# A change to a kernel

A Trainium2 kernel in raw Bass. Each change is traced through the code before it is run; then its result is given, and at the end why.

## The inputs

From the reference program:

~~~python
kernel_name = 'mk_gnn_preln_d2_gnn_r8_2a121a'
~~~

The reference program's inputs, by name, type and shape:

~~~text
x: float32 [1250, 512]
src: int32 [40000]
dst: int32 [40000]
edge_attr_64: float32 [40000, 64]
edge_weight: float32 [40000]
L0_gnn_W1: float32 [1088, 512]
L0_gnn_b1: float32 [512]
L0_gnn_W2: float32 [512, 512]
L0_gnn_b2: float32 [512]
L0_gnn_W3: float32 [1024, 512]
L0_gnn_b3: float32 [512]
L0_gnn_W4: float32 [512, 512]
L0_gnn_b4: float32 [512]
L0_gnn_gamma: float32 [512]
L0_gnn_beta: float32 [512]
L1_gnn_U: float32 [512, 64]
L1_gnn_s: float32 [64]
L1_gnn_Vt: float32 [64, 512]
L1_gnn_bias: float32 [512]
~~~

## The kernel

This version passes the check below. Parts that the changes do not touch are left out, as marked.

~~~python
import concourse.bass as bass
from concourse import mybir
from concourse.alu_op_type import AluOpType as ALU
from contextlib import ExitStack
F32 = mybir.dt.float32
F32R = mybir.dt.float32r
I32 = mybir.dt.int32
ACT = mybir.ActivationFunctionType
AX = mybir.AxisListType
P = 128
H = 512
KC = H // P
N = 1250
NCH = -(-N // P)
NP = NCH * P
NTAIL = N - (NCH - 1) * P
E = 40000
SUB = 4
G = SUB * P
NG = -(-E // G)
FULL = E // G
ETAIL = E - FULL * G
ED = 64
R = 64
WIN = 32
# ... lines 26 to 35 left out
class At:
    def __init__(self, reg, const):
        self.reg, self.const = reg, const
    def __add__(self, n):
        return At(self.reg, self.const + n)
    def val(self, mult=1, add=0):
        c = self.const * mult + add
        return c if self.reg is None else self.reg * (2 * SUB * mult) + c
    def group(self, mult=1, add=0):
        c = self.const // SUB * mult + add
        return c if self.reg is None else self.reg * (2 * mult) + c
    def pair(self, mult, add=0):
        c = self.const // (2 * SUB) * mult + add
        return c if self.reg is None else self.reg * mult + c
    @property
    def j(self):
        return self.const % SUB
    @property
    def par(self):
        return self.const // SUB % 2
    def has(self, n):
        return self.reg is not None or 0 <= self.const < n
def slots(eng, first, head, tail, last, step):
    for s in range(first, head):
        step(At(None, s))
    with eng.Fori(head // (2 * SUB), tail // (2 * SUB)) as i:
        for k in range(2 * SUB):
            step(At(i, k))
    for s in range(tail, last):
        step(At(None, s))
# ... lines 66 to 72 left out
def phase(nc, wide_i, narrow, general):
    def both(engine, e):
        span = e.value_load(wide_i[0:1, 0:1], min_val=0, max_val=NP)
        with e.If(span < WIN):
# ... lines 77 to 121 left out
class Line:
    def __init__(self, sem):
        self.sem, self.n = sem, 0
    def inc(self, ins, by=1):
        ins.then_inc(self.sem, by)
        self.n += by
        return self.n
def gnn_two_layers(nc, x, src_idx, dst_rows, src_cols, dst_cols, eaT, ew_cols, W1, b1, W2, b2, W3, b3, W4, b4,
                   gamma, beta, U, sv, Vt, bias, out):
    ctx = ExitStack()
    names = set()
    def sem(name):
        assert name not in names
        names.add(name)
        return ctx.enter_context(nc.semaphore(name))
# ... lines 137 to 147 left out
    def row_bcast(ap, n, parts):
        return ap.rearrange("(a n) -> a n", a=1).to_broadcast([parts, n])
    A_d = dram("A_tab", (NP, H))
# ... lines 151 to 153 left out
    agg_d = dram("agg_tab", (NP, H))
    Sh_d = dram("Sh_tab", (NP, R))
    Sl_d = dram("Sl_tab", (NP, R))
    win_d = dram("win_tab", (NG, 2))
    with ctx:
        pst, sb, _ = scope()
        ctx.enter_context(pst)
        ident = sb("ident", [P, P])
        iota_w = sb("iota_w", [P, WIN])
        iota_p = sb("iota_p", [P, 1])
        base_b = sb("base_b", [P, NG, 2])
# ... lines 165 to 170 stand in the diff
        W4raw, W4l = twice(sb, "W4l", [P, KC, H])
        q_w3 = [sem(f"q_w3_{i}") for i in range(3)]
# ... lines 173 to 180 stand in the diff
            link(e.tensor_tensor(t, r, r, ALU.mult))
            link(e.tensor_tensor(t, t, var, ALU.mult))
            link(e.tensor_scalar(t, t, -0.5, 1.5, ALU.mult, ALU.add))
            link(e.tensor_tensor(r, r, t, ALU.mult))
        st, sb1, ps1 = scope()
        with st:
            xs = sb1("xs", [P, NCH, H])
            hs = sb1("hs", [P, NCH, H])
            w1h = sb1("w1h", [P, 2 * KC, H], F32R)
# ... lines 190 to 196 stand in the diff
            mx = sb1("mx", [NG, 1])
            iota_i = sb1("iota_i", [P, WIN], I32)
            iop_i = sb1("iop_i", [P, 1], I32)
            stats = sb1("stats", [P, NCH, 6])
            mv = sb1("mv", [P, NCH, 2])
            var = sb1("var", [P, NCH])
            lnv = sb1("lnv", [P, NCH])
            rstd = sb1("rstd", [P, NCH])
            nmr = sb1("nmr", [P, NCH])
            tmp = sb1("tmp", [P, NCH])
            ta = [sb1(f"ta{i}", [P, H]) for i in range(2)]
            tb = [sb1(f"tb{i}", [P, H]) for i in range(2)]
            tbh = [sb1(f"tbh{i}", [P, H], F32R) for i in range(2)]
            tbl = [sb1(f"tbl{i}", [P, H], F32R) for i in range(2)]
            zero = sb1("zero", [P, NCH * H // ZERO_DMAS])
            pT = [ps1(f"pT{i}") for i in range(2)]
            pA = [ps1(f"pA{i}") for i in range(2)]
            pB = [ps1(f"pB{i}") for i in range(2)]
            q_x = [sem(f"q_x{i}") for i in range(2)]
            q_dst = sem("q_dst")
# ... lines 217 to 222 stand in the diff
            q_h = sem("q_h")
            c_g = Line(sem("c_g"))
            c_v = Line(sem("c_v"))
            c_a = sem("c_a")
            c_hT = sem("c_hT")
            c_tr = sem("c_tr")
            c_hi = sem("c_hi")
            c_lo = sem("c_lo")
            c_A = sem("c_A")
            c_B = sem("c_B")
# ... lines 233 to 239 stand in the diff
                    i = c % 2
                    if c == 0:
                        e.wait_ge(q_b1, 16)
                    e.wait_ge(c_B, c + 1)
                    if c >= 2:
                        e.wait_ge(q_st[i], 48 * (c // 2))
                    e.tensor_tensor(tb[i][:], pB[i][:, :], b1b[:], ALU.add).then_inc(c_tb, 1)
# ... lines 247 to 249 left out
                    e.tensor_tensor(tbl[i][:], tb[i][:], tbh[i][:], ALU.subtract).then_inc(c_tb, 1)
# ... lines 251 to 264 left out
                def _(e):
                    def link(ins):
                        c_v.inc(ins)
                        e.wait_ge(c_v.sem, c_v.n)
                    def later():
                        e.wait_ge(c_v.sem, c_v.n)
                    def variances(i):
                        c0, c1 = BATCH[i]
                        e.wait_ge(q_x[i], (16, 32)[i])
                        for c in range(c0, c1):
                            c_v.inc(e.bn_stats(stats[:, c, :], xs[:, c, :]))
                        later()
                        for c in range(c0, c1):
                            c_v.inc(e.bn_aggr(mv[:, c, :], stats[:, c, :]))
                        later()
                        link(e.tensor_scalar(var[:, c0:c1], mv[:, c0:c1, 1], LN_EPS, None, ALU.add))
                        v["var", i] = c_v.n
                    def scales(i):
# ... lines 283 to 287 left out
                        v["rstd", i] = c_v.n
                    def split_w1(i):
# ... lines 290 to 292 left out
                        link(e.tensor_tensor(w1l[:, k, :], w1raw[:, k, :], w1h[:, k, :], ALU.subtract))
                        v["w1", i] = c_v.n
                    def windows():
                        e.wait_ge(q_dst, 32)
                        c_v.inc(e.tensor_reduce(win[:, 0:1], dsti[:, :], AX.X, ALU.min))
                        link(e.tensor_reduce(mx[:], dsti[:, :], AX.X, ALU.max))
                        link(e.tensor_scalar(win[:, 0:1], win[:, 0:1], float(NP - WIN), None, ALU.min))
                        link(e.tensor_tensor(win[:, 1:2], mx[:], win[:, 0:1], ALU.subtract))
                        v["win"] = c_v.n
                        c_v.inc(e.tensor_copy(dcol[:], dcoli[:]))
                    def iotas():
                        e.wait_ge(c_g.sem, 3)
                        c_v.inc(e.tensor_copy(iota_w[:], iota_i[:]))
# ... lines 306 to 330 stand in the diff
                    scales(0)
                    split_w1(0)
                    for c in range(NCH):
                        i = c % 2
                        e.wait_ge(c_hi, c + 1)
                        e.tensor_tensor(nTl[:, :, c * P:(c + 1) * P], pT[i][:, :].rearrange("p (k n) -> p k n", k=KC),
                                        nTh[:, :, c * P:(c + 1) * P], ALU.subtract).then_inc(c_lo, 1)
# ... lines 338 to 342 left out
                @blk.gpsimd
                def _(e):
                    c_g.inc(e.memset(ident[:], 0.0))
                    c_g.inc(e.iota(iota_i[:], pattern=[[1, WIN]], base=0, channel_multiplier=0))
                    c_g.inc(e.iota(iop_i[:], pattern=[[0, 1]], base=0, channel_multiplier=1))
# ... lines 348 to 354 stand in the diff
                    for c in range(NCH):
                        for i in range(2):
                            c0, c1 = BATCH[i]
                            if c == max(c0 - 1, 0):
                                e.wait_ge(c_v.sem, v["var", i])
# ... lines 360 to 362 left out
                            if c == c0:
                                e.wait_ge(c_v.sem, v["rstd", i])
                        e.activation(hs[:, c, :], xs[:, c, :], ACT.Relu, bias=nmr[:, c:c + 1],
# ... lines 366 to 371 left out
                def _(e):
                    e.wait_ge(c_g.sem, 4)
                    def tables(c):
# ... lines 375 to 379 left out
                        for half, bank, done in ((0, pA[i], c_A), (1, pB[i], c_B)):
                            n = 0
                            if c == 0:
                                e.wait_ge(c_v.sem, v["w1", half])
                            for k in range(KC):
                                for a, w in ((nTh, w1h), (nTl, w1h), (nTh, w1l)):
                                    last = e.matmul(bank[:, :], a[:, k, c * P:(c + 1) * P], w[:, half * KC + k, :],
# ... lines 387 to 389 left out
                    for c in range(NCH):
# ... lines 391 to 393 left out
                        for k in range(KC):
                            last = e.transpose(pT[c % 2][:, k * P:(k + 1) * P], hs[:, c, k * P:(k + 1) * P], ident[:])
# ... lines 396 to 400 left out
                def _(e):
# ... lines 402 to 407 left out
                    w1_half(0)
                    w1_half(1)
                    e.dma_start(b1b[:], row_bcast(b1, H, P)).then_inc(q_b1, 16)
                    e.dma_start(xs[:, half:NCH - 1, :], xv[:, half:NCH - 1, :]).then_inc(q_x[1], 16)
                    e.wait_ge(c_pad, 1)
# ... lines 413 to 422 stand in the diff
                        i = c % 2
                        rows = slice(c * P, (c + 1) * P)
                        e.wait_ge(c_ta, c + 1)
                        e.dma_start(A_d[rows, :], ta[i][:]).then_inc(q_st[i], 16)
                        e.wait_ge(c_tb, 3 * c + 3)
                        e.dma_start(Bh_d[rows, :], tbh[i][:].bitcast(F32)).then_inc(q_st[i], 16)
                        e.dma_start(Bl_d[rows, :], tbl[i][:].bitcast(F32)).then_inc(q_st[i], 16)
                    for c in range(NCH):
                        store_tables(c)
                        if c == 1:
                            e.wait_ge(c_v.sem, v["zero"])
                            for i in range(ZERO_DMAS):
                                e.dma_start(agg_d[i * NP // ZERO_DMAS:(i + 1) * NP // ZERO_DMAS, :]
                                            .rearrange("(p c) n -> p (c n)", p=P), zero[:]).then_inc(q_h, 16)
                        if c == 3:
                            e.wait_ge(c_v.sem, v["win"])
                            e.dma_start(win_d, win[:]).then_inc(q_win, 16)
                            e.wait_ge(q_win, 16)
                            e.dma_start(base_b[:].rearrange("p g a -> p (g a)"),
                                        row_bcast(win_d.rearrange("g a -> (g a)"), 2 * NG, P)).then_inc(q_winb, 16)
# ... lines 443 to 448 left out
                        if c == 7:
                            e.wait_ge(c_hT, half)
                            e.dma_start(h_d[0:half * P, :].rearrange("(c p) n -> p c n", p=P), hs[:, 0:half, :])\
                             .then_inc(q_h, 16)
                        if c == 8:
# ... lines 454 to 459 stand in the diff
        with est:
            narrow, general = Work(), Work()
            edge_narrow(narrow, scope, sem, locals())
            edge_general(general, scope, sem, locals())
            phase(nc, wide_i, narrow, general)
        xst, sb, _ = scope()
        with xst:
            x1 = sb("x1", [P, NCH, H])
# ... lines 468 to 475 stand in the diff
    DVE_PRE = 4
# ... lines 477 to 484 stand in the diff
    FIRST, LOOP0 = -PREP_AHEAD[0], 16
    LOOP1 = 4 * FULL - 16
    LAST = 4 * NG + SEG_LAG + 2
    PRES = 4 * NG
    MSGS = 4 * FULL + 1
    assert (LOOP1 - LOOP0) % 8 == 0 and G * FULL + ETAIL == E and 0 < ETAIL <= P
    st, sb, ps = scope()
    with st:
        xg = [sb(f"xg{i}", [P, SUB, H]) for i in range(2)]
        idx = [sb(f"idx{i}", [P, SUB], I32) for i in range(2)]
        ea = [sb(f"ea{i}", [P, G]) for i in range(2)]
        db = [sb(f"db{i}", [64, G], I32) for i in range(2)]
        M1 = [sb(f"M1_{i}", [P, G], F32R) for i in range(2)]
        M2 = [sb(f"M2_{i}", [P, G], F32R) for i in range(2)]
        hTh = [sb(f"hTh{i}", [P, KC, G], F32R) for i in range(2)]
        hTl = [sb(f"hTl{i}", [P, KC, G], F32R) for i in range(2)]
        rp = [sb(f"rp{i}", [P, G]) for i in range(2)]
        rm = [sb(f"rm{i}", [P, H]) for i in range(2)]
# ... lines 503 to 509 stand in the diff
        q_in = [sem(f"e_in{i}") for i in range(2)]
        q_win = [sem(f"e_win{i}") for i in range(2)]
        q_ix = [sem(f"e_ix{i}") for i in range(2)]
        q_ga = [sem(f"e_ga{i}") for i in range(2)]
        q_acc = sem("e_acc")
        s_go = sem("e_go")
        s_prep = sem("e_prep")
        s_oh = sem("e_oh")
        s_pre = sem("e_pre")
        s_msg = sem("e_msg")
        s_seg = sem("e_seg")
        a_pre = sem("a_pre")
# ... lines 522 to 528 stand in the diff
        def wait(e, s, val):
            if not (isinstance(val, int) and val < 1):
                e.wait_ge(s, val)
        @work.on("sync")
        def _(e):
            def loads(u):
                p, n = u.par, ETAIL if tail(u) else G
                wait(e, q_ga[p], u.pair(64, 0))
                e.dma_start(idx[p][:], src_idx[bass.ds(u.group(), 1), :, :].rearrange("a p s -> (a p) s"))\
                 .then_inc(q_ix[p], 16)
                wait(e, s_prep, u.group(4, -4))
                for a, b in HALF:
                    e.dma_start(ea[p][a:b, 0:n], eaT[:, bass.ds(u.group(G), n)]).then_inc(q_in[p], 16)
                e.dma_start(db[p][:, 0:n], dst_rows[bass.ds(u.group(), 1), 0:n].to_broadcast([64, n]))\
                 .then_inc(q_in[p], 16)
                b = e.value_load(base_i[0:1, bass.ds(u.group(), 1)], min_val=0, max_val=NP - WIN)
                wait(e, s_pre, u.val(1, -4))
                e.dma_start(eaW1[p][0:32, :].bitcast(F32), Bh_d[bass.ds(b, WIN), :]).then_inc(q_win[p], 16)
                e.dma_start(eaW1[p][32:64, :].bitcast(F32), Bl_d[bass.ds(b, WIN), :]).then_inc(q_win[p], 16)
            loads(At(None, 0))
            loads(At(None, 4))
            with e.Fori(1, FULL // 2) as i:
# ... lines 551 to 586 stand in the diff
                    e.wait_ge(q_win[p], u.pair(32, 32))
                    e.wait_ge(s_prep, u.group(4, 4))
                for t in range(SUB if w == G else 1):
                    r = min(P, w)
                    e.matmul(bank[:, t * P:t * P + r], xg[p][0:r, t, j * P:(j + 1) * P], ident[0:r, 0:r],
                             start=t == 0, stop=False, is_transpose=True, skip_group_check=True)
                e.matmul(bank[:, 0:w], eaW1[p][:, j * P:(j + 1) * P], M1[p][:, 0:w], start=False, stop=False,
                         skip_group_check=True)
                e.matmul(bank[:, 0:w], eaW2[:, j * P:(j + 1) * P], M2[p][:, 0:w], start=False, stop=True,
# ... lines 596 to 617 stand in the diff
                                 start=True, stop=True)
                m.then_inc(s_seg, 1)
            def step(s):
                if (s + PRE_AHEAD).has(PRES):
                    pre(s + PRE_AHEAD)
                if s.has(MSGS):
                    msg(s)
# ... lines 625 to 630 stand in the diff
            def pre_chain(u, k):
# ... lines 632 to 638 stand in the diff
                    e.wait_ge(v_sq, u.val(1, 1))
                    e.activation(t, t, ACT.Ln, bias=1.0, scale=0.5 / (SQ * SQ)).then_inc(a_pre, 1)
                elif k == 3:
                    e.wait_ge(a_pre, u.val(3, 2))
                    e.activation(t, t, ACT.Exp, scale=-1.0).then_inc(a_pre, 1)
            def msg_chain(m, k):
                r = ETAIL if tail(m) else P
                t = rm[m.const % 2][0:r, :]
                if k == 0:
                    wait(e, v_msg, m.val(1, -1))
                    e.wait_ge(s_msg, m.val(1, 1))
                    e.activation(t, bm[m.j][0:r, :], ACT.Exp).then_inc(a_msg, 1)
                    return
                e.wait_ge(a_msg, m.val(4, k))
                if k == 1:
                    e.activation(t, t, ACT.Square, bias=SQ, scale=SQ).then_inc(a_msg, 1)
                elif k == 2:
                    e.activation(t, t, ACT.Ln, bias=0.5, scale=0.5 / (SQ * SQ)).then_inc(a_msg, 1)
                else:
                    e.activation(t, t, ACT.Exp, scale=-1.0).then_inc(a_msg, 1)
            def step(s):
                u, m = s + PRE_AHEAD, s + -ACT_MSG
                for pre, k in ((1, 0), (0, 0), (0, 1), (1, 2), (0, 2), (1, 3), (0, 3)):
                    if pre and u.has(PRES):
                        pre_chain(u, k)
                    if not pre and m.has(MSGS):
# ... lines 665 to 667 left out
        def _(e):
            def prep(u, k):
                p, n, gs = u.par, ETAIL if tail(u) else G, bass.ds(u.group(), 1)
                if k == 0:
                    e.wait_ge(q_in[p], u.pair(48, 48))
                    wait(e, s_pre, u.val(1, -4))
                    e.tensor_copy(M2[p][:, 0:n], ea[p][:, 0:n]).then_inc(s_prep, 1)
                elif k == 1:
                    e.tensor_copy(M1[p][64:128, 0:n], ea[p][64:128, 0:n]).then_inc(s_prep, 1)
                elif k == 2:
                    e.tensor_scalar(M1[p][0:64, 0:n], db[p][:, 0:n], base_b[0:64, gs, 0], iota_p[0:64, :],
                                    ALU.subtract, ALU.is_equal).then_inc(s_prep, 1)
                else:
                    e.wait_ge(s_prep, u.group(4, 1))
# ... lines 682 to 690 stand in the diff
                e.wait_ge(a_pre, u.val(3, 1))
                e.scalar_tensor_tensor(t, t, 2.0 * SQ, t, ALU.add, ALU.mult).then_inc(v_sq, 1)
            def pre(u, k):
                w, p, j = ETAIL if tail(u) else G, u.par, u.j
# ... lines 695 to 718 stand in the diff
                    square(v)
                if u.has(PRES):
# ... lines 721 to 739 stand in the diff
    A_d, Bh_d, Bl_d, agg_d, eaT, src_cols, dst_cols, W1, W2, b2, dcol, ident, row_bcast = (
        k[n] for n in ("A_d", "Bh_d", "Bl_d", "agg_d", "eaT", "src_cols", "dst_cols", "W1", "W2", "b2", "dcol",
                       "ident", "row_bcast"))
    st, sb, ps = scope()
    with st:
        idx_all = sb("g_idx_all", [P, 2, NG * SUB], I32)
        idx = sb("g_idx", [P, 2], I32)
# ... lines 747 to 751 left out
        b2b = sb("g_b2b", [P, H])
# ... lines 753 to 757 left out
        oh = sb("g_oh", [P, NP])
# ... lines 759 to 766 left out
        def mish():
            act = lambda e: e.activation
            return [("scalar", 1, one(act, rho[:], xa[:], ACT.Exp)),
                    ("scalar", 1, one(act, rho[:], rho[:], ACT.Square, bias=SQ, scale=SQ)),
                    ("scalar", 1, one(act, rho[:], rho[:], ACT.Ln, bias=0.5, scale=0.5 / (SQ * SQ))),
                    ("scalar", 1, one(act, rho[:], rho[:], ACT.Exp, scale=-1.0)),
                    ("vector", 1, one(lambda e: e.scalar_tensor_tensor, t[:], rho[:], 1.0, xa[:], ALU.subtract, ALU.mult))]
# ... lines 774 to 781 left out
        def subtile(i, r):
            def copy_idx(e, s):
                e.tensor_copy(idx[:], idx_all[:, :, bass.ds(i, 1)].rearrange("p a b -> p (a b)")).then_inc(s, 1)
            def gather(e, s):
                for dst, tab, col in ((xa[0:r, :], A_d, 0), (xb[0:r, 0, :], Bh_d, 1), (xb[0:r, 1, :], Bl_d, 1)):
                    e.indirect_dma_start(out=dst, out_offset=None, in_=tab, in_offset=bass.IndirectOffsetOnAxis(
                        ap=idx[0:r, col:col + 1], axis=0)).then_inc(s, 16)
            def load_ea(e, s):
                e.dma_start(ea[:, 0:r], eaT[:, bass.ds(i * P, r)]).then_inc(s, 16)
            def transposes(e, s):
                for c in range(KC):
                    last = e.transpose(pT[:, c * P:(c + 1) * P], t[:, c * P:(c + 1) * P], ident[:])
# ... lines 794 to 798 left out
            def products(half):
                def step(e, s):
                    for n in range(NCH // 2):
                        c = half * (NCH // 2) + n
                        last = e.matmul(pa[n][:, :], oh[0:r, c * P:(c + 1) * P], t[0:r, :], start=True, stop=True)
                    last.then_inc(s, 1)
                return step
            def adds(half):
                def step(e, s):
                    for n in range(NCH // 2):
                        c = half * (NCH // 2) + n
                        e.tensor_tensor(agg[:, c, :], agg[:, c, :], pa[n][:, :], ALU.add).then_inc(s, 1)
                return step
            tt = lambda e: e.tensor_tensor
            return [("vector", 1, copy_idx),
# ... lines 814 to 816 left out
                    ("vector", 1, one(tt, xa[0:r, :], xa[0:r, :], xb[0:r, 0, :], ALU.add)),
                    ("vector", 1, one(tt, xa[0:r, :], xa[0:r, :], xb[0:r, 1, :], ALU.add)),
                    ("vector", 1, one(tt, xa[0:r, :], xa[0:r, :], px[0:r, :], ALU.add)),
# ... lines 820 to 823 left out
                    ("vector", 1, one(tt, xa[:], px[:, :], b2b[:], ALU.add)),
                    *mish(),
                    ("vector", 1, one(lambda e: e.tensor_scalar, oh[:], iota_n[:], dcol[:, bass.ds(i, 1)], None, ALU.is_equal)),
                    ("tensor", 1, products(0)), ("vector", NCH // 2, adds(0)),
                    ("tensor", 1, products(1)), ("vector", NCH // 2, adds(1))]
        def program(engine, e):
# ... lines 830 to 832 left out
            with e.Fori(0, SUB * FULL) as i:
                chain.run(engine, e, subtile(i, P), i)
            chain.done(subtile(0, P), SUB * FULL)
            chain.run(engine, e, subtile(SUB * FULL, ETAIL))
            chain.done(subtile(0, P))
        @work.on("sync")
        def _(e):
# ... lines 840 to 843 left out
            e.dma_start(b2b[:], row_bcast(b2, H, P)).then_inc(q_k, 16)
            program("sync", e)
            e.wait_ge(chain.s, chain.n)
            e.dma_start(agg_d.rearrange("(c p) n -> p c n", p=P), agg[:]).then_inc(q_agg, 16)
# ... lines 848 to 860 left out
def node_phase(nc, scope, sem, k):
    ident, nTh, nTl, x1, W3raw, W3l, W4raw, W4l, q_w3 = (
        k[n] for n in ("ident", "nTh", "nTl", "x1", "W3raw", "W3l", "W4raw", "W4l", "q_w3"))
    x, h_d, agg_d, b3, b4 = (k[n] for n in ("x", "h_d", "agg_d", "b3", "b4"))
    gamma, beta, U, sv, Sh_d, Sl_d, row_bcast, newton = (
# ... lines 866 to 868 left out
    st, sb, ps = scope()
    with st:
# ... lines 871 to 938 left out
        with nc.Block() as blk:
            @blk.sync
            def _(e):
                def rows(tab, b, n):
                    return tab[first(b) * P:(first(b) + n) * P, :].rearrange("(c p) n -> p c n", p=P)
                def load_ag(b):
# ... lines 945 to 947 left out
                    e.dma_start(ag[:, 0:n, :], rows(agg_d, b, n)).then_inc(q_ag[b], 16)
# ... lines 949 to 972 left out
                e.dma_start(b4b[:], row_bcast(b4, H, P)).then_inc(q_c, 16)
                e.dma_start(gab[:], row_bcast(gamma, H, P)).then_inc(q_c, 16)
                e.dma_start(beb[:], row_bcast(beta, H, P)).then_inc(q_c, 16)
                e.dma_start(svb[:], row_bcast(sv, R, P)).then_inc(q_c, 16)
# ... lines 977 to 990 left out
            def _(e):
                e.wait_ge(q_c, 6 * 16)
                for b in range(NB):
                    e.wait_ge(q_h[b], 16)
                    for c in range(len(BLK[b])):
                        e.tensor_tensor(HB[b][:, c, :], HB[b][:, c, :], b4b[:], ALU.add).then_inc(s_hb, 1)
                    e.wait_ge(q_x[b], 16 if b < NB - 1 else 32)
                    for c in range(len(BLK[b])):
                        r = NTAIL if first(b) + c == NCH - 1 else P
                        e.tensor_tensor(XB[b][0:r, c, :], XB[b][0:r, c, :], beb[0:r, :], ALU.add).then_inc(s_xb, 1)
            @blk.scalar
            def _(e):
# ... lines 1003 to 1015 left out
                def chain(b, fs):
                    w = len(BLK[b]) * P
                    for f in fs:
# ... lines 1019 to 1023 left out
                        e.activation(t, t, ACT.Square, bias=SQ, scale=SQ).then_inc(s_rho, 1)
                        e.wait_ge(s_rho, 4 * i + 2)
                        e.activation(t, t, ACT.Ln, bias=0.5, scale=0.5 / (SQ * SQ)).then_inc(s_rho, 1)
# ... lines 1027 to 1067 left out
            def _(e):
# ... lines 1069 to 1076 left out
                def lo_agg(b):
                    for i, c in enumerate(BLK[b]):
                        e.wait_ge(s_ah, c + 1)
                        e.tensor_tensor(aTl[:, :, i * P:(i + 1) * P], pt[c % 2][:, :].rearrange("p (k n) -> p k n", k=KC),
                                        aTh[:, :, i * P:(i + 1) * P], ALU.subtract).then_inc(s_al, 1)
                def load_x(b, f):
# ... lines 1083 to 1086 left out
                    e.tensor_scalar(xf[i % 2][:, 0:w], pu[i % 2][:, 0:w], b3c[:, f:f + 1], None, ALU.add).then_inc(s_xf, 1)
                def mish(b, f):
# ... lines 1089 to 1097 left out
                    e.tensor_tensor(lo, t, hi, ALU.subtract).then_inc(s_xf, 1)
# ... lines 1099 to 1102 left out
                def norm(i, n):
                    for j in range(n):
                        (link if j == n - 1 else lambda ins: None)(e.bn_aggr(mv[:, j, :], stats[:, j, :]))
                    e.tensor_scalar(var[:, 0:n], mv[:, 0:n, 1], LN_EPS, None, ALU.add).then_inc(s_var, 1)
                    e.wait_ge(s_r, 2 * i + 2)
                    newton(e, link, var[:, 0:n], rstd[:, 0:n], tmp[:, 0:n])
                def add_out(b):
                    n = len(BLK[b])
                    for j, c in enumerate(BLK[b]):
                        e.wait_ge(s_o, c + 1)
                        e.wait_ge(s_hb, c + 1)
                        e.tensor_tensor(x1[:, c, :], po[c % 2][:, :], HB[b][:, j, :], ALU.add).then_inc(s_ln, 1)
# ... lines 1115 to 1140 left out
                def store_S(b):
                    for c in BLK[b]:
# ... lines 1143 to 1150 left out
                        e.tensor_tensor(Sl[i][:], Ss[i][:], Sh[i][:], ALU.subtract).then_inc(s_Sv, 1)
                def lo_w(i, raw, hi, lo, sign):
                    if i:
                        e.wait_ge(s_wh, i)
                    e.scalar_tensor_tensor(lo, raw, sign, hi, ALU.mult, ALU.subtract).then_inc(s_wl, 1)
# ... lines 1156 to 1271 left out
def conv_phase(nc, scope, sem, k):
    x1, row_bcast, wide_i = (k[n] for n in ("x1", "row_bcast", "wide_i"))
    src_cols, ew_cols, Vt, bias, out = (k[n] for n in ("src_cols", "ew_cols", "Vt", "bias", "out"))
    st, sb, ps = scope()
    with st:
# ... lines 1277 to 1298 left out
        def prelude(engine, e):
            if engine == "sync":
# ... lines 1301 to 1304 left out
                e.dma_start(bib[:], row_bcast(bias, H, P)).then_inc(q_v, 16)
            elif engine == "gpsimd":
                e.iota(iota_ni[:], pattern=[[1, NP]], base=0, channel_multiplier=0).then_inc(s_c, 1)
            elif engine == "vector":
# ... lines 1309 to 1319 left out
                e.tensor_tensor(ew2[:, :, 0], ewc[:], ew2[:, :, 1], ALU.subtract).then_inc(s_c, 1)
# ... lines 1321 to 1325 left out
        with nc.Block() as blk:
# ... lines 1327 to 1336 left out
            def _(e):
# ... lines 1338 to 1340 left out
                for c in range(NCH):
                    r, t = min(P, N - c * P), res[c % 2]
                    e.wait_ge(s_f, c + 1)
                    e.tensor_tensor(t[0:r, :], pf[c % 2][0:r, :], bib[0:r, :], ALU.add).then_inc(s_r, 1)
                    e.wait_ge(s_r, 2 * c + 1)
                    e.scalar_tensor_tensor(x1[0:r, c, :], t[0:r, :], 0.0, x1[0:r, c, :], ALU.max, ALU.add).then_inc(s_r, 1)
# ... lines 1347 to 1362 left out
def conv_narrow(work, scope, sem, k, c):
    iota_p, base_b, base_i, Sh_d, Sl_d, dst_rows = (
# ... lines 1365 to 1368 left out
    st, sb, ps = scope()
    with st:
# ... lines 1371 to 1388 left out
        def tail(u):
            return u.reg is None and u.const >= 4 * FULL
        def wait(e, s, val):
            if not (isinstance(val, int) and val < 1):
                e.wait_ge(s, val)
# ... lines 1394 to 1402 left out
        def _(e):
            prelude("sync", e)
            def loads(u):
                p, n = u.par, ETAIL if tail(u) else G
                wait(e, s_oT, u.group(1, -1))
# ... lines 1408 to 1410 left out
                wait(e, s_g, u.group(1, -1))
                e.dma_start(Sw[p][0:32, :].bitcast(F32), Sh_d[bass.ds(b, WIN), :]).then_inc(q_w[p], 16)
                e.dma_start(Sw[p][32:64, :].bitcast(F32), Sl_d[bass.ds(b, WIN), :]).then_inc(q_w[p], 16)
# ... lines 1414 to 1418 left out
        def _(e):
            def step(u):
                if tail(u):
                    return
                for i, j in enumerate(range(BY_ACT, SUB)):
                    wait(e, s_sa, u.group(4, i - 5))
                    e.activation(d2[2 * u.par + i][:], iota_n[:, 0:NPAIR], ACT.Square, bias=nscol[:, bass.ds(u.val(1, j), 1)])\
                     .then_inc(s_sa, 1)
                for i, j in enumerate(range(BY_ACT, SUB)):
                    e.wait_ge(s_sa, u.group(4, i + 1))
                    wait(e, s_sc, u.val(1, j + 1 - SUB))
                    e.activation(so[j][:], d2[2 * u.par + i][:], ACT.Relu, bias=1.0, scale=-1.0).then_inc(s_sa, 1)
# ... lines 1431 to 1433 left out
        def _(e):
            prelude("vector", e)
            def oneT(u):
                p, n = u.par, ETAIL if tail(u) else G
                e.wait_ge(q_in[p], u.pair(16, 16))
                wait(e, s_g, u.group(1, -1))
                e.tensor_scalar(oT[p][:, 0:n], db[p][:, 0:n], base_b[0:64, bass.ds(u.group(), 1), 0], iota_p[0:64, :],
                                ALU.subtract, ALU.is_equal).then_inc(s_oT, 1)
            def weigh(u):
                p, n, r = u.par, 1 if tail(u) else SUB, ETAIL if tail(u) else P
                e.wait_ge(s_g, u.group(1, 1))
                wait(e, s_lo, u.group(1, -1))
# ... lines 1446 to 1448 left out
            def hi(u):
                p, n, r = u.par, 1 if tail(u) else SUB, ETAIL if tail(u) else P
                e.wait_ge(s_gw, u.group(1, 1))
                wait(e, s_sc, u.val(1, -4))
                e.tensor_copy(ghl[p][0:r, 0:n, :, 0:R], gw[p][0:r, 0:n, :, :]).then_inc(s_hi, 1)
            def lo(u):
                p, n, r = u.par, 1 if tail(u) else SUB, ETAIL if tail(u) else P
                e.wait_ge(s_hi, u.group(1, 1))
                e.tensor_tensor(ghl[p][0:r, 0:n, :, R:2 * R], gw[p][0:r, 0:n, :, :], ghl[p][0:r, 0:n, :, 0:R], ALU.subtract)\
                 .then_inc(s_lo, 1)
            def onehot(u, j):
                r = ETAIL if tail(u) else P
                wait(e, s_sc, u.val(1, j + 1 - SUB))
                e.tensor_scalar(so[j][0:r, :], iota_n[0:r, 0:NPAIR], scol[0:r, bass.ds(u.val(1, j), 1)], None,
                                ALU.is_equal).then_inc(s_so, 1)
# ... lines 1464 to 1480 left out
        def _(e):
            def rows_of(u):
                p, n, r = u.par, 1 if tail(u) else SUB, ETAIL if tail(u) else P
                e.wait_ge(q_w[p], u.pair(32, 32))
                e.wait_ge(s_oT, u.group(1, 1))
                wait(e, s_gw, u.group(1, -1))
# ... lines 1487 to 1490 left out
            def scatter(u):
                p, last = u.par, tail(u)
                r = ETAIL if last else P
                for j in range(1 if last else SUB):
                    if j == 0:
                        e.wait_ge(s_lo, u.group(1, 1))
                    if j == BY_ACT and (u + 8).has(4 * NG):
                        rows_of(u + 8)
                    if j >= BY_ACT:
                        e.wait_ge(s_sa, u.group(4, j + 1))
                    else:
                        e.wait_ge(s_so, u.group(BY_ACT, j + 1))
# ... lines 1503 to 1511 left out
def conv_general(work, scope, sem, k, c):
    Sh_d, Sl_d, dst_cols = (k[n] for n in ("Sh_d", "Sl_d", "dst_cols"))
    iota_n, scol, ew2, pc, prelude, s_c = (c[n] for n in ("iota_n", "scol", "ew2", "pc", "prelude", "s_c"))
    st, sb, _ = scope()
    with st:
        idx_all = sb("h_idx_all", [P, NG * SUB], I32)
        idx = sb("h_idx", [P, 1], I32)
        S = sb("h_S", [P, 2, R])
# ... lines 1520 to 1524 left out
        def subtile(i, r, first=False, last=False):
            def copy_idx(e, s):
                e.tensor_copy(idx[:], idx_all[:, bass.ds(i, 1)]).then_inc(s, 1)
            def gather(e, s):
                for n, tab in enumerate((Sh_d, Sl_d)):
                    e.indirect_dma_start(out=S[0:r, n, :], out_offset=None, in_=tab, in_offset=bass.IndirectOffsetOnAxis(
                        ap=idx[0:r, 0:1], axis=0)).then_inc(s, 16)
            def add(e, s):
                e.tensor_tensor(S[0:r, 0, :], S[0:r, 0, :], S[0:r, 1, :], ALU.add).then_inc(s, 1)
# ... lines 1534 to 1539 left out
            def lo(e, s):
                e.tensor_tensor(ghl[0:r, :, R:2 * R], g[0:r, :, :], ghl[0:r, :, 0:R], ALU.subtract).then_inc(s, 1)
# ... lines 1542 to 1544 left out
            def scatter(e, s):
                for odd in range(2):
                    for b, (c0, w) in enumerate(SBLK):
                        m = e.matmul(pc[odd][b][:, 0:w], ghl[0:r, odd, :], so[0:r, c0:c0 + w], start=first, stop=last,
                                     skip_group_check=True)
# ... lines 1550 to 1607 left out
~~~

## The check

Each version is built for the chip and then run in the instruction-level simulator with its race detector on. The run must end, and the outputs must be finite and agree with the reference within bounds. A version can fail by a data race, a semaphore race, a deadlock, NaN or inf, wrong values, a read of memory that it has not written, or a refusal by the build. The simulator fills memory that was never written with NaN and refuses most reads of bytes that still belong to an earlier tile. The race detector takes semaphore waits and drains, with what follows from them, as order. Queue order serves between TensorE's matmuls and transposes, except in the row-tile case below; on another engine it does not order a compute instruction's write after an earlier compute instruction's read, whatever the distance. It also counts as data races, when nothing orders them, two engines on one PSUM bank and 32-partition quadrant, reads included; two matmuls from different row tiles of one tiling mode into one bank and quadrant; and two Pool instructions in which different Q7 cores both read or both write the same 16 partitions, the cores being counted from each operand's start partition. A wait on an engine's compute instruction covers its earlier compute instructions. Most reads of SBUF or PSUM bytes last written under another tensor's name are refused, padding included.

## Change 1, to the kernel above

~~~diff
--- before.py
+++ after.py
@@ -165,6 +165,7 @@
         base_i = sb("base_i", [1, NG], I32)
         wide_i = sb("wide_i", [1, 1], I32)
         dcol = sb("dcol", [P, NG * SUB])
+        drel = sb("drel", [P, NG * SUB])
         nTh = sb("nTh", [P, KC, NP], F32R)
         nTl = sb("nTl", [P, KC, NP], F32R)
         W3raw, W3l = twice(sb, "W3l", [P, 2 * KC, H])
@@ -173,8 +174,7 @@
         est, sb, _ = scope()
         W2h = sb("W2h", [P, KC, H], F32R)
         W2raw, W2l = twice(sb, "W2l", [P, KC, H])
-        b2r = sb("b2r", [P, H], F32R)
-        ones = sb("ones", [P, P], F32R)
+        b2b = sb("b2b", [P, H])
         eaW2 = sb("eaW2", [P, H], F32R)
         eaW1 = [sb(f"eaW1_{i}", [P, H], F32R) for i in range(2)]
         def newton(e, link, var, r, t):
@@ -190,7 +190,6 @@
             w1raw, w1l = twice(sb1, "w1l", [P, 2 * KC, H])
             wcraw = sb1("wcraw", [P, H])
             b1b = sb1("b1b", [P, H])
-            b2raw = sb1("b2raw", [P, H])
             dsti = sb1("dsti", [NG, G], I32)
             dcoli = sb1("dcoli", [P, NG * SUB], I32)
             win = sb1("win", [NG, 2])
@@ -217,6 +216,7 @@
             q_w1 = [sem(f"q_w1_{i}") for i in range(2)]
             q_w2 = sem("q_w2")
             q_b1 = sem("q_b1")
+            q_b2 = sem("q_b2")
             q_win = sem("q_win")
             q_winb = sem("q_winb")
             q_st = [sem(f"q_st{i}") for i in range(2)]
@@ -233,7 +233,6 @@
             c_ta = sem("c_ta")
             c_tb = sem("c_tb")
             c_pad = sem("c_pad")
-            c_bz = sem("c_bz")
             v = {}
             with nc.Block() as blk:
                 def store_b(e, c):
@@ -306,25 +305,25 @@
                         link(e.tensor_scalar(iop_i[:], iop_i[:], WIN - 1, None, ALU.bitwise_and))
                         c_v.inc(e.tensor_copy(iota_p[:], iop_i[:]))
                     def w2_hi():
-                        e.wait_ge(q_w2, 5 * 16)
+                        e.wait_ge(q_w2, 3 * 16)
                         c_v.inc(e.tensor_scalar(W2h[:], W2raw[:], -1.0, None, ALU.mult))
                         c_v.inc(e.tensor_copy(eaW2[:], wcraw[:]))
                         for i in range(2):
                             c_v.inc(e.tensor_copy(eaW1[i][64:128, :], wcraw[64:128, :]))
-                        c_v.inc(e.tensor_copy(b2r[:], b2raw[:]))
                     def w2_lo():
                         later()
                         c_v.inc(e.scalar_tensor_tensor(W2l[:], W2raw[:], -1.0, W2h[:], ALU.mult, ALU.subtract))
                         c_v.inc(e.tensor_tensor(eaW2[64:128, :], wcraw[64:128, :], eaW2[64:128, :], ALU.subtract))
-                        c_v.inc(e.tensor_tensor(b2r[32:64, :], b2raw[32:64, :], b2r[32:64, :], ALU.subtract))
                     def bases():
                         e.wait_ge(q_winb, 16)
                         c_v.inc(e.tensor_copy(base_i[0:1, :], base_b[0:1, :, 0]))
                         c_v.inc(e.tensor_reduce(wide_i[0:1, :], base_b[0:1, :, 1], AX.X, ALU.max))
+                        c_v.inc(e.tensor_tensor(drel[:].rearrange("p (g s) -> p g s", s=SUB),
+                                                dcol[:].rearrange("p (g s) -> p g s", s=SUB),
+                                                base_b[:, :, 0:1].to_broadcast([P, NG, SUB]), ALU.subtract))
                     between = {0: [lambda: split_w1(1)], 1: [lambda: variances(1)], 2: [windows],
                                3: [lambda: scales(1), iotas], 4: [w2_hi], 5: [w2_lo], 6: [bases]}
                     e.memset(xs[:, NCH - 1, :], 0.0).then_inc(c_pad, 1)
-                    e.memset(b2raw[:], 0.0).then_inc(c_bz, 1)
                     c_v.inc(e.memset(zero[:], 0.0))
                     v["zero"] = c_v.n
                     variances(0)
@@ -348,7 +347,6 @@
                     e.wait_ge(c_g.sem, 1)
                     c_g.inc(e.affine_select(out=ident[:], in_=ident[:], compare_op=ALU.not_equal, fill=1.0,
                                             base=0, pattern=[[-1, P]], channel_multiplier=1))
-                    c_g.inc(e.memset(ones[:].bitcast(F32), 1.0))
                 @blk.scalar
                 def _(e):
                     e.preload_act_table_set("natural_log_exp_and_others")
@@ -413,10 +411,8 @@
                     e.dma_start(xs[0:NTAIL, NCH - 1, :], x[(NCH - 1) * P:N, :]).then_inc(q_x[1], 16)
                     for a, b in HALF:
                         e.dma_start(wcraw[a:b, :], W1[2 * H:2 * H + ED, :]).then_inc(q_w2, 16)
-                    e.wait_ge(c_bz, 1)
-                    for p in (0, 32):
-                        e.dma_start(b2raw[p:p + 1, :], b2.rearrange("(a n) -> a n", a=1)).then_inc(q_w2, 16)
                     e.dma_start(W2raw[:], W2.rearrange("(c p) n -> p c n", p=P)).then_inc(q_w2, 16)
+                    e.dma_start(b2b[:], row_bcast(b2, H, P)).then_inc(q_b2, 16)
                     e.dma_start(dsti[:], dst_rows).then_inc(q_dst, 16)
                     e.dma_start(dcoli[:], dst_cols).then_inc(q_dst, 16)
                     def store_tables(c):
@@ -454,6 +450,7 @@
                             e.wait_ge(c_hT, NCH)
                             e.dma_start(h_d[half * P:, :].rearrange("(c p) n -> p c n", p=P), hs[:, half:, :])\
                              .then_inc(q_h, 16)
+                    e.wait_ge(q_b2, 16)
                     e.wait_ge(q_st[0], 48 * (NCH // 2))
                     e.wait_ge(q_st[1], 48 * (NCH // 2))
                     e.wait_ge(q_h, 16 * (ZERO_DMAS + 2))
@@ -468,8 +465,8 @@
             node_phase(nc, scope, sem, locals())
             conv_phase(nc, scope, sem, locals())
 def edge_narrow(work, scope, sem, k):
-    ident, iota_w, iota_p, base_b, base_i, dcol = (k[n] for n in ("ident", "iota_w", "iota_p", "base_b", "base_i", "dcol"))
-    W2h, W2l, b2r, ones, eaW2, eaW1 = (k[n] for n in ("W2h", "W2l", "b2r", "ones", "eaW2", "eaW1"))
+    ident, iota_w, iota_p, base_b, base_i, drel = (k[n] for n in ("ident", "iota_w", "iota_p", "base_b", "base_i", "drel"))
+    W2h, W2l, b2b, eaW2, eaW1 = (k[n] for n in ("W2h", "W2l", "b2b", "eaW2", "eaW1"))
     A_d, Bh_d, Bl_d, agg_d, eaT, src_idx, dst_rows = (k[n] for n in ("A_d", "Bh_d", "Bl_d", "agg_d", "eaT", "src_idx", "dst_rows"))
     PRE_AHEAD = 5
     ACT_MSG = 1
@@ -477,8 +474,9 @@
     DVE_MSG = 2
     SEG_LAG = 3
     PREP_AHEAD = (9, 8, 8, 7)
-    GATHER_AHEAD = 8
+    GATHER_AHEAD = 9
     ACC_LAG = 8
+    ACCS = 2
     MBUF = 2 * SUB
     BANK = (0, 1, 2, 0, 1, 2, 0, 1)
     BACK = (2, 2, 3, 3, 3, 3, 3, 3)
@@ -503,7 +501,7 @@
         tp = [sb(f"tp{i}", [P, G]) for i in range(2)]
         tm = [sb(f"tm{i}", [P, H]) for i in range(MBUF)]
         oh = [sb(f"oh{i}", [P, SUB, WIN]) for i in range(2)]
-        ev = [sb(f"ev{i}", [SUB * WIN, H]) for i in range(2)]
+        ev = [sb(f"ev{i}", [ACCS * WIN, H]) for i in range(2)]
         bp = [ps(f"bp{i}") for i in range(3)]
         bm = [ps(f"bm{i}") for i in range(4)]
         bs = ps("bs")
@@ -522,7 +520,10 @@
         v_sq = sem("v_sq")
         a_msg = sem("a_msg")
         v_pre = sem("v_pre")
+        g_pre = sem("g_pre")
         v_msg = sem("v_msg")
+        v_bias = sem("v_bias")
+        v_ev = sem("v_ev")
         s_ev = sem("e_ev")
         def tail(u):
             return u.reg is None and u.const >= 4 * FULL
@@ -551,36 +552,44 @@
                 loads(At(i, 0))
                 loads(At(i, 4))
             loads(At(None, 4 * FULL))
-            e.wait_ge(q_acc, 16 * MSGS)
+            e.wait_ge(q_acc, 16 * (ACCS * FULL + 1))
         @work.on("gpsimd")
         def _(e):
             def gather(u):
-                p, n, r = u.par, 1 if tail(u) else SUB, ETAIL if tail(u) else P
-                e.wait_ge(q_ix[p], u.pair(16, 16))
-                wait(e, s_pre, u.val(1, -4))
+                p, t, r = u.par, u.j, ETAIL if tail(u) else P
+                if t == 0:
+                    e.wait_ge(q_ix[p], u.pair(16, 16))
+                    wait(e, s_pre, u.val(1, -4))
                 e.sem_inc(s_go, 1)
-                for t in range(n):
-                    e.indirect_dma_start(out=xg[p][0:r, t, :], out_offset=None, in_=A_d,
-                                         in_offset=bass.IndirectOffsetOnAxis(ap=idx[p][0:r, t:t + 1], axis=0))\
-                     .then_inc(q_ga[p], 16)
-            def accumulate(u):
+                e.indirect_dma_start(out=xg[p][0:r, t, :], out_offset=None, in_=A_d,
+                                     in_offset=bass.IndirectOffsetOnAxis(ap=idx[p][0:r, t:t + 1], axis=0))\
+                 .then_inc(q_ga[p], 16)
+            def low(u):
+                w, p, j = ETAIL if tail(u) else G, u.par, u.j
+                e.wait_ge(v_pre, u.val(2, 2))
+                e.tensor_tensor(hTl[p][:, j, 0:w], tp[u.const % 2][:, 0:w], hTh[p][:, j, 0:w], ALU.subtract)\
+                 .then_inc(g_pre, 1)
+            def accumulate(u, a):
                 b = e.value_load(base_i[0:1, bass.ds(u.group(), 1)], min_val=0, max_val=NP - WIN)
-                q = u.j * WIN
                 e.wait_ge(s_ev, u.group(1, 1))
-                wait(e, q_acc, u.val(16))
-                e.dma_start(agg_d[bass.ds(b, WIN), :], ev[u.par][q:q + WIN, :], accum_op=ALU.add).then_inc(q_acc, 16)
+                wait(e, q_acc, u.group(16 * ACCS, 16 * a))
+                e.dma_start(agg_d[bass.ds(b, WIN), :], ev[u.par][a * WIN:(a + 1) * WIN, :], accum_op=ALU.add)\
+                 .then_inc(q_acc, 16)
             def step(s):
-                if s.j == 0 and (s + GATHER_AHEAD).has(4 * NG):
+                if (s + GATHER_AHEAD).has(MSGS):
                     gather(s + GATHER_AHEAD)
-                if (s + -ACC_LAG).has(4 * FULL):
-                    accumulate(s + -ACC_LAG)
+                if (s + DVE_PRE).has(PRES):
+                    low(s + DVE_PRE)
+                q = s + -ACC_LAG
+                if q.j in (0, 2) and q.has(4 * FULL):
+                    accumulate(q, q.j // 2)
             slots(e, FIRST, LOOP0, LOOP1, LAST, step)
-            accumulate(At(None, 4 * FULL))
+            accumulate(At(None, 4 * FULL), 0)
         @work.on("tensor")
         def _(e):
             def pre(u):
                 j, p, w, bank = u.j, u.par, ETAIL if tail(u) else G, bp[BANK[u.const % 8]]
-                wait(e, v_pre, u.val(3, 1 - 3 * BACK[u.const % 8]))
+                wait(e, v_pre, u.val(2, 1 - 2 * BACK[u.const % 8]))
                 if j == 0:
                     n = 16 if tail(u) else 64
                     e.wait_ge(q_ga[p], u.pair(64, n))
@@ -596,22 +605,21 @@
                          skip_group_check=True).then_inc(s_pre, 1)
             def msg(u):
                 j, p, r = u.j, u.par, ETAIL if tail(u) else P
-                wait(e, v_msg, u.val(1, -3))
+                wait(e, v_bias, u.val(1, -3))
                 bank = bm[j]
-                e.matmul(bank[0:r, :], ones[:, 0:r], b2r[:], start=True, stop=False)
                 for c in range(KC):
                     if j == 0:
-                        e.wait_ge(v_pre, u.val(3, 3 * c + 3))
+                        e.wait_ge(g_pre, u.val(1, c + 1))
                     for a, w in ((hTh, W2h), (hTl, W2h), (hTh, W2l)):
                         last = e.matmul(bank[0:r, :], a[p][:, c, j * P:j * P + r], w[:, c, :], start=False,
-                                        stop=c == KC - 1 and w is W2l)
+                                        stop=c == KC - 1 and w is W2l, skip_group_check=True)
                 last.then_inc(s_msg, 1)
             def seg(u):
                 p, last, r = u.par, tail(u), ETAIL if tail(u) else P
                 n = 1 if last else SUB
                 first = u + (1 - n)
                 e.wait_ge(v_msg, u.val(1, 1))
-                e.wait_ge(s_oh, u.val(1, 1))
+                e.wait_ge(s_oh, u.group(1, 1))
                 wait(e, s_ev, u.group())
                 for j in range(n):
                     m = e.matmul(bs[j * WIN:(j + 1) * WIN, :], oh[p][0:r, j, :], tm[(first.const + j) % MBUF][0:r, :],
@@ -625,6 +633,8 @@
                 q = s + -SEG_LAG
                 if (q.j == SUB - 1 and q.has(4 * FULL)) or (q.reg is None and q.const == 4 * FULL):
                     seg(q)
+            for j in range(SUB):
+                e.matmul(bm[j][:, :], ident[:], b2b[:], start=True, stop=True)
             slots(e, FIRST, LOOP0, LOOP1, LAST, step)
         @work.on("scalar")
         def _(e):
@@ -632,7 +642,7 @@
                 w = ETAIL if tail(u) else G
                 t = rp[u.const % 2][:, 0:w]
                 if k == 0:
-                    wait(e, v_pre, u.val(3, 1 - 6))
+                    wait(e, v_pre, u.val(2, 1 - 4))
                     e.wait_ge(s_pre, u.val(1, 1))
                     e.activation(t, bp[BANK[u.const % 8]][:, 0:w], ACT.Exp, bias=LNSQ).then_inc(a_pre, 1)
                 elif k == 2:
@@ -682,9 +692,12 @@
                     e.tensor_tensor(M2[p][0:64, 0:n], ea[p][0:64, 0:n], M2[p][0:64, 0:n], ALU.subtract)\
                      .then_inc(s_prep, 1)
             def onehot(u):
+                n = 1 if tail(u) else SUB
                 wait(e, s_seg, u.group(1, -1))
-                e.tensor_scalar(oh[u.par][:, u.j, 0:WIN], iota_w[:], base_b[:, bass.ds(u.group(), 1), 0],
-                                dcol[:, bass.ds(u.val(), 1)], ALU.add, ALU.is_equal).then_inc(s_oh, 1)
+                e.tensor_tensor(oh[u.par][:, 0:n, :],
+                                iota_w[:].rearrange("p (s w) -> p s w", s=1).to_broadcast([P, n, WIN]),
+                                drel[:, bass.ds(u.val(), n)].rearrange("p (s w) -> p s w", w=1).to_broadcast([P, n, WIN]),
+                                ALU.is_equal).then_inc(s_oh, 1)
             def square(u):
                 w = ETAIL if tail(u) else G
                 t = rp[u.const % 2][:, 0:w]
@@ -695,24 +708,25 @@
                 t = tp[u.const % 2][:, 0:w]
                 if k == 0:
                     e.wait_ge(a_pre, u.val(3, 3))
+                    wait(e, g_pre, u.val(1, -1))
                     e.scalar_tensor_tensor(t, rp[u.const % 2][:, 0:w], 1.0, bp[BANK[u.const % 8]][:, 0:w],
                                            ALU.subtract, ALU.mult).then_inc(v_pre, 1)
                     return
-                e.wait_ge(v_pre, u.val(3, k))
-                if k == 1:
-                    if j == 0:
-                        wait(e, s_msg, u.val(1, -4))
-                    e.tensor_copy(hTh[p][:, j, 0:w], t).then_inc(v_pre, 1)
-                else:
-                    e.tensor_tensor(hTl[p][:, j, 0:w], t, hTh[p][:, j, 0:w], ALU.subtract).then_inc(v_pre, 1)
+                e.wait_ge(v_pre, u.val(2, 1))
+                if j == 0:
+                    wait(e, s_msg, u.val(1, -4))
+                e.tensor_copy(hTh[p][:, j, 0:w], t).then_inc(v_pre, 1)
             def msg(m):
                 r = ETAIL if tail(m) else P
                 wait(e, s_seg, m.group(1, -1))
                 e.wait_ge(a_msg, m.val(4, 4))
                 e.scalar_tensor_tensor(tm[m.const % MBUF][0:r, :], rm[m.const % 2][0:r, :], 1.0, bm[m.j][0:r, :],
                                        ALU.subtract, ALU.mult).then_inc(v_msg, 1)
+            def bias(m):
+                e.wait_ge(v_msg, m.val(1, 1))
+                e.tensor_copy(bm[m.j][:, :], b2b[:]).then_inc(v_bias, 1)
             def step(s):
-                u, m, v = s + DVE_PRE, s + -DVE_MSG, s + PRE_AHEAD
+                u, m, v, f = s + DVE_PRE, s + -DVE_MSG, s + PRE_AHEAD, s + -(DVE_MSG + 1)
                 if u.has(PRES):
                     pre(u, 0)
                 if v.has(PRES):
@@ -721,19 +735,24 @@
                     pre(u, 1)
                 q = s + -(SEG_LAG + 1)
                 if (q.j == SUB - 1 and q.has(4 * FULL)) or (q.reg is None and q.const == 4 * FULL):
-                    n = WIN if tail(q) else SUB * WIN
+                    n = ACCS * WIN
                     e.wait_ge(s_seg, q.group(1, 1))
-                    wait(e, q_acc, q.group(16 * SUB, -16 * SUB))
-                    e.tensor_copy(ev[q.par][0:n, :], bs[0:n, :]).then_inc(s_ev, 1)
+                    wait(e, q_acc, q.group(16 * ACCS, -16 * ACCS))
+                    if tail(q):
+                        e.tensor_copy(ev[q.par][0:WIN, :], bs[0:WIN, :]).then_inc(s_ev, 1)
+                    else:
+                        e.tensor_copy(ev[q.par][:], bs[0:n, :]).then_inc(v_ev, 1)
+                        e.wait_ge(v_ev, q.group(1, 1))
+                        e.tensor_tensor(ev[q.par][:], bs[n:2 * n, :], ev[q.par][:], ALU.add).then_inc(s_ev, 1)
+                if f.has(MSGS - SUB):
+                    bias(f)
                 if m.has(MSGS):
                     msg(m)
-                if u.has(PRES):
-                    pre(u, 2)
                 for k in range(4):
                     g = s + PREP_AHEAD[k]
                     if g.j == 0 and g.has(4 * NG):
                         prep(g, k)
-                if s.has(MSGS):
+                if s.j == 0 and s.has(MSGS):
                     onehot(s)
             slots(e, FIRST, LOOP0, LOOP1, LAST, step)
 def edge_general(work, scope, sem, k):
~~~

### Trace

1. Hunks in order.
 - Setup: `drel` [P, 316] is added to the persistent buffers. `b2r`, `ones`, `b2raw` and `c_bz` go. `b2b` [P,H] and `q_b2` arrive, and the `q_w2` wait drops from 5 to 3 DMAs.
 - `bases` writes `drel`.
 - `edge_narrow`: `GATHER_AHEAD` becomes 9, `ACCS=2`, `ev` becomes 64 rows, and `g_pre`, `v_bias`, `v_ev` are new.
 - Pool: one gather per subtile, `low` writes `hTl`, two accumulates per group.
 - Tensor: the `v_pre` factor becomes 2, `bm` is seeded, and all `msg` matmuls use `start=False`.
 - Scalar: the `v_pre` factor becomes 2.
 - Vector: one `onehot` per group, `bias` rewrites `bm`, and evacuation folds 128 rows to 64.

2. Constants: FULL=78, ETAIL=64, NG=79, MSGS=313, PRES=316. Slots run from -9 to 320, with the loop over 16..295.

3. Setup counts. `q_w2` gets two `wcraw` halves plus `W2raw`, which is 48 = `3 * 16`. `c_g` now ends at 4, and the printed waits are 3 and 4. `b2b` is a DMA, and sync does `e.wait_ge(q_b2, 16)` before its block ends, so it is written before the edge phase.

4. Is `dcol` complete when `drel` reads it on the same engine? `dcol` is copied last in `windows` (c=2), after `v["win"]`. `w2_lo` (c=5) calls `later()`, which waits for every `c_v` so far, and `bases` runs at c=6. `base_b` is behind `q_winb`. Column 4g+s minus base g matches `"p (g s)"`. The differences are small integers, exact in fp32, so `iota_w == drel` equals the old test.

5. Gathers. Slot -9 issues u=0, so none is missed; u=312 is issued at slot 303 with 64 rows. For u=4g, `wait(e, s_pre, u.val(1, -4))` gives 4g-4, the last `pre` of group g-2, the previous reader of `xg[p]`. t=1..3 are issued after that wait. Each group adds 64 to `q_ga[p]`, and the tail adds 16 to 39*64, as `pre` waits. `idx[p]` is reloaded only after `u.pair(64, 0)`.

6. `v_pre` now counts 2u+1 (tp) and 2u+2 (hTh). Bank reuse waits for 2(u-BACK)+1, the last read of that bank or a later read. Scalar's rp reuse waits for 2(u-2)+1 = 2u-3, printed as `u.val(2, 1 - 4)`.

7. `low` on Pool: its operands are `tp`, `hTh` and `hTl`, all SBUF, so PSUM is untouched. All start at partition 0, so core k keeps its own 16 partitions.
 - It waits for 2u+2, covering both inputs.
 - Can `tp` be overwritten under it? DVE's `wait(e, g_pre, u.val(1, -1))` for u+2 asks for u+1, so `low(u)` is done.
 - Can `hTh` be rewritten while `low(u-8)` reads? The same wait covers it.
 - `hTl` against the tensor reads of group g-2: the hTh copy at j=0 waited for `s_msg` 4g-4, and `low` waited for that copy.
 - `msg(4g)` waits for `g_pre` 4g+1..4g+4; for the tail, 313..316, and `low` reaches 315.

8. Is there a cycle through the Pool queue? Tensor `pre(4g)` at step 4g-5 needs the gather 4g+3 at Pool step 4g-6. Before that gather comes `low(4g-3)` at Pool step 4g-7, needing DVE step 4g-7. That step needs at most square(4g-2), from tensor step 4g-7. Gather 4g at Pool step 4g-9 needs `pre(4g-5)` at tensor step 4g-10. The accumulate at Pool step 4g-8 (group g-4) needs the evacuation at DVE step 4g-9. `msg(u)` needs `bias(u-4)` at DVE step u-1, which needs square(u+4) from tensor step u-1. Every arrow points backward, so no cycle closes.

9. The PSUM seed. Can `start=False` overwrite the bias? The Trainium skill (PSUM page) says VectorE writes neither set nor clear the written bits, and a matmul without `first_mm` adds where the bit is set. The prologue `e.matmul(bm[j][:, :], ident[:], b2b[:], start=True, stop=True)` sets the bits over the whole 128x512 bank and leaves b2b there. No later matmul with `start=True` targets `bm`; `bs` and `bp` are other banks. Three `bp`, four `bm` and one `bs` make eight. So each group adds onto `bias`'s copy. A nonzero seed is unsafe where the bit is clear, and it is set here.

10. Who orders the seed? u=0..3 have values ≤0 and rely on the prologue in TensorE order. u=4 waits for `v_bias` 1, `bias(0)`. u=312 waits for 309, and `f.has(MSGS - SUB)` runs f=0..308. `bias(m)` waits for `v_msg` m+1, and `msg(m)` waited for scalar's 4m+4, so both readers of `bm` are finished. The next scalar read comes after `s_msg`. The sign agrees: the negated W2 meets a negated mish, and b2 is added.

11. `onehot` at s=4g writes all four columns after `s_seg` g-1, which is group g-2's seg. `seg` waits for `s_oh` g+1. For the tail n=1, and `drel` column 312 exists. `iota_w` and `drel` both start at partition 0, so the cross-quadrant hazard does not arise.

12. Evacuation: the copy takes `bs[0:64]`, then `v_ev` g+1 is awaited, then `bs[64:128]` is added. Is the shifted operand legal? Only one input is PSUM, and the other is SBUF at partition 0; the Trainium skill (VectorE page) describes the quadrant refusal for SBUF inputs, and only one is present. Start 64 with 64 rows stays inside the bank. `s_ev` is raised by the second instruction, and `seg` of g+1 waits for it, so the bank is free. Subtiles 0+2 and 1+3 share the group's base, so the sum is preserved. The tail copies only the 32 rows that were written.

13. Accumulates. Group g fires at Pool steps 4g+8 and 4g+10, after `s_ev` g+1 and `q_acc` 32g+16a, so they are serialized. DVE reuses `ev[p]` after 32g-32, all of groups up to g-2. The tail waits for 32*78=2496; sync's total is 16*157=2512, which agrees. The last group-77 call is at slot 318, inside LAST.

14. Space: the narrow phase grows by 752 bytes per partition (drel 1264 less `ones` 512, with `b2b` replacing `b2r`). With each `twice` pair taken as one buffer, printed buffers total about 194 KB of about 212,800 bytes. Later phases carry 1264 bytes more; their totals cannot be formed, as their allocations are left out. Three semaphores are added net. Whether hidden names collide or the pool is full cannot be seen.

15. Weighing: no fault was met. The riskiest new access is `msg` accumulating onto VectorE-written `bm`. It is closed by the prologue's `start=True` matmul over the full bank together with `wait(e, v_bias, u.val(1, -3))`. What remains is the builder's view of the Pool subtraction into F32R and of the partition-shifted PSUM add; nothing printed speaks against either. The forecast is a pass.

Verdict before the run: it passes the check (chance of passing: 78 in 100).

### Result

The version passed the check. It also gave the right result on a Trainium2 chip.

## Why change 1 passed

A near version failed with a data race:

~~~text
RaceCondition: Single-core race (core 0)
WRITE(bm0) without proper synchronization with prior op READ(bm0) which is DVE instruction #131, but this WRITE is only synchronized with DVE instructions through #128.
Prior Instruction I-2605 : DVE TensorScalarPtr wait:S[a_msg]>=4 out=[dt.float32@tm0_set:[[512, 128], [1, 512]]] in=[dt.float32@rm0_set:[[512, 128], [1, 512]], 1, dt.float32@bm0_set:[[512, 128], [1, 512]]] op0=AluOpType.subtract reverse0=False op1=AluOpType.mult reverse1=False apply_transpose=False is_tensor_scalar_addr=False is_scalar_tensor_tensor=True is_tensor_tensor_scan=False negate_second_output=False  update:S[v_msg]++1
[cut]
~~~

From that version to this one:

~~~diff
--- before.py
+++ after.py
@@ -723,8 +723,9 @@
                 e.scalar_tensor_tensor(tm[m.const % MBUF][0:r, :], rm[m.const % 2][0:r, :], 1.0, bm[m.j][0:r, :],
                                        ALU.subtract, ALU.mult).then_inc(v_msg, 1)
-                if (m + SUB).has(MSGS):
-                    e.tensor_copy(bm[m.j][:, :], b2b[:]).then_inc(v_bias, 1)
+            def bias(m):
+                e.wait_ge(v_msg, m.val(1, 1))
+                e.tensor_copy(bm[m.j][:, :], b2b[:]).then_inc(v_bias, 1)
             def step(s):
-                u, m, v = s + DVE_PRE, s + -DVE_MSG, s + PRE_AHEAD
+                u, m, v, f = s + DVE_PRE, s + -DVE_MSG, s + PRE_AHEAD, s + -(DVE_MSG + 1)
                 if u.has(PRES):
                     pre(u, 0)
@@ -744,4 +745,6 @@
                         e.wait_ge(v_ev, q.group(1, 1))
                         e.tensor_tensor(ev[q.par][:], bs[n:2 * n, :], ev[q.par][:], ALU.add).then_inc(s_ev, 1)
+                if f.has(MSGS - SUB):
+                    bias(f)
                 if m.has(MSGS):
                     msg(m)
~~~

The place most easily broken is the rewrite of `bm`. DVE's `msg(m)` reads `bm[m.j]` into `tm`, and the bias copy then overwrites the whole bank on the same engine. By the check's rule, queue order on an engine other than TensorE does not order a write after an earlier read, whatever the distance, so a wait must cover that read. Here `bias(m)` begins with `e.wait_ge(v_msg, m.val(1, 1))`, and `msg(m)` raises `v_msg` to m+1. Scalar's `Exp` read of the bank is covered too: `msg(m)` waited for `a_msg` at 4m+4.

The near version issued the copy straight after `msg` with no wait. Its message names that pair from one side: the prior read is DVE instruction #131, the `TensorScalarPtr` that reads `bm0`, writes `tm0` and updates `v_msg`; the write is synchronized only through #128. The write is not printed as an instruction, but the `tensor_copy` into `bm[m.j]` is the only candidate in the lines that differ. The fix also moves the copy one step later through `f`, before `msg(m)`.

The seed value holds because the prologue's `start=True` matmul sets the written bits of each full bank, and no later matmul on `bm` clears them.

The trace in hindsight. The forecast was right. Step 10 decided it: `bias(m)` waits for `v_msg` m+1, so both readers of `bm` are finished; step 9 settled the nonzero seed.

Step 8 holds on a recount: `f` is s-3, so `bias(u-4)` runs at DVE step u-1, and `low(4g-3)` needs DVE step 4g-7 (4g-3-4). Step 3 is incomplete in "the printed waits are 3 and 4": Pool's own `e.wait_ge(c_g.sem, 1)` is printed too, and 4 increments satisfy it as well.

Step 14 rested partly on left-out allocations, as it said. The run settles its doubts over space and names, and step 15's over the F32R subtraction on Pool and the partition-shifted add; the chip run gave the right result as well.

To carry over. When an engine other than TensorE rewrites a PSUM bank that it has just read, look for a wait or an explicit drain that covers that read before the write, since queue order does not count. Where matmuls then add onto the rewritten seed, check that an earlier `start=True` matmul set the bits over the whole bank and that none clears them later.
